# A change to a kernel

A Trainium2 kernel in raw Bass. Each change is traced through the code before it is run; then its result is given, and at the end why.

## The inputs

The reference program's inputs, by name, type and shape:

~~~text
L0_attn_hidden_states: float32 [4, 512, 1024]
L0_attn_Wq: float32 [1024, 1024]
L0_attn_Wk: float32 [1024, 1024]
L0_attn_Wv: float32 [1024, 1024]
L0_attn_Wo: float32 [1024, 1024]
L0_ffn_weight: float32 [1024, 1024]
L0_ffn_bias: float32 [1024]
L0_ffn_gate_w: float32 [8, 1024]
L0_ffn_in_channel_scale: float32 [8, 1024]
L0_ffn_out_channel_scale: float32 [8, 1024]
~~~

## The kernel

This version passes the check below. Parts that the changes do not touch are left out, as marked.

~~~python
from contextlib import ExitStack
import concourse.bass as bass
from concourse import mybir
F32 = mybir.dt.float32
F32R = mybir.dt.float32r
BF16 = mybir.dt.bfloat16
ALU = mybir.AluOpType
ACT = mybir.ActivationFunctionType
AX = mybir.AxisListType
P = 128
BATCH, SEQ, EMBED = 4, 512, 1024
KT = EMBED // P
QT = SEQ // P
# ... lines 14 to 18 left out
STEPS = 2 * 2 * PAIRS
MASK = -1.0e9 / 8.0
PHI, PLO = 0, 1
# ... lines 22 to 26 left out
def raw(ap):
    return ap.bitcast(F32)
def split_matmuls(pe, out, hi_lo_stationary, hi_lo_moving, first=True, final=True):
    (sh, sl), (mh, ml) = hi_lo_stationary, hi_lo_moving
# ... lines 31 to 46 stand in the diff
        moments = sb("ff_moments", [P, 2, 2], F32)
        ln = sb("ff_ln", [P, 7, 2], F32)
        logit_t = sb("ff_logit_t", [2 * EXPERTS, SEQ], F32)
        parts = sb("ff_parts", [P, QT, 2 * EXPERTS], F32)
        route = sb("ff_route", [P, QT, EXPERTS], F32)
        route_e = sb("ff_route_e", [P, QT, EXPERTS], F32)
# ... lines 53 to 60 stand in the diff
        z = keep["z"]
        w_rows = keep["w_stage"]
        w_sign = out_sc[:].rearrange("p a b -> p (a b)").bitcast(BF16).rearrange("p (a n) -> p a n", a=2)
        gate_rows = xs_full[0:EXPERTS, :, :].rearrange("p a b -> p (a b)")
        chan_rows = z
        tr_ps = psum("ff_tr", [P, 2, 4, P])
        small_ps = psum("ff_small", [P, SEQ])
# ... lines 68 to 79 stand in the diff
        gate_mm, gate_sb, gate_tr = sem("ff_gate_mm"), sem("ff_gate_sb"), sem("ff_gate_tr")
        shifted, expd, route_ok, route_tr, route_sb = (sem("ff_shifted"), sem("ff_expd"), sem("ff_route_ok"),
# ... lines 82 to 90 stand in the diff
                slot = X_SLOT[n]
                before = [i for i in range(n) if X_SLOT[i] == slot]
                if before:
                    sp.wait_ge(x_tr, 2 * (before[-1] + 1))
                elif slot >= 3:
# ... lines 96 to 104 stand in the diff
                sp.dma_start(xn_store[j, :, 1, :, :], raw(xn[j][PLO][:])).then_inc(xn_out[j], 16)
            def store_z(n):
                sp.wait_ge(z_add, n + 1)
                sp.dma_start(z_store[n * P:(n + 1) * P, :], z[:, n % 2, :]).then_inc(z_out[n % 2], 16)
# ... lines 109 to 143 stand in the diff
                sp.wait_ge(xn_out[i], 32)
        @block.tensor
        def _(pe):
# ... lines 147 to 153 stand in the diff
            def gate_w_transposes():
                pe.wait_ge(gate_in, 16)
                for k in range(KT):
                    last = pe.transpose(gate_ps[:, k, :], gate_rows[:, k * P:(k + 1) * P], keep["ident"][0:EXPERTS, 0:EXPERTS])
                last.then_inc(gate_w_tr, 1)
# ... lines 159 to 170 stand in the diff
                hi, lo = xn[j % 2]
                pe.wait_ge(x_lo, 8 * (j + 1))
# ... lines 173 to 178 left out
            def gate_transposes(j):
                pe.wait_ge(gate_sb, 2 * j + 1)
                for t in range(QT):
                    last = pe.transpose(small_ps[:, 16 * t:16 * t + 16], logit_t[:, t * P:(t + 1) * P],
                                        keep["ident"][0:2 * EXPERTS, 0:2 * EXPERTS])
                last.then_inc(gate_tr, 1)
# ... lines 185 to 189 left out
            def in_scale(j, k):
                if k == 0:
                    pe.wait_ge(route_sb, j + 1)
                    pe.wait_ge(x_lo, 8 * (j + 1))
                if k >= 2:
                    pe.wait_ge(scaled, KT * j + k - 1)
                pe.matmul(tr_ps[:, k % 2, :, :], keep["chan_in"][:, k * P:(k + 1) * P], route_t[:, j % 2, :],
                          start=True, stop=True).then_inc(sc_mm, 1)
            def ffn(n, ks):
                j, t = divmod(n, QT)
                tok = slice(t * P, (t + 1) * P)
                for k in ks:
                    if k == 0 and n >= 2:
                        pe.wait_ge(z_mul, n - 1)
                    if k % 4 == 0:
                        h = k // 4
                        if 2 * n + h >= 1:
                            pe.wait_ge(osc_sb, 2 * n + h)
                        pe.matmul(osc_ps[:], route_t[:, j % 2, tok], keep["chan_out"][:, h * HALF:(h + 1) * HALF],
                                  start=True, stop=True).then_inc(osc_mm, 1)
                    if t == 0:
                        pe.wait_ge(xs_l, KT * j + k + 1)
                    for part in (xs_hi, xs_lo):
                        for o in range(2):
                            last = pe.matmul(z_ps[n % 2][:, o, :], part[:, k, tok],
                                             keep["sign_t"][:, k, o * HALF:(o + 1) * HALF],
# ... lines 216 to 218 left out
                if ks[-1] == KT - 1:
                    last.then_inc(z_mm, 1)
            pe.wait_ge(ident_copies, 2)
            sign_transposes(0)
            x_transposes(0)
# ... lines 224 to 247 stand in the diff
                for k in range(4):
                    in_scale(j, k + 4)
                    ffn(QT * j, (k,))
                ffn(QT * j, range(4, 7))
                if more:
                    x_transposes(m)
                ffn(QT * j, range(7, KT))
                ffn(QT * j + 1, range(4))
                if more:
                    x_transposes(m + 1)
# ... lines 258 to 267 left out
                if more:
                    gate_transposes(j + 1)
                ffn(QT * j + 2, range(6, KT))
                ffn(QT * j + 3, range(4))
                if more:
                    route_transposes(j + 1)
                for k in range(4, KT):
                    ffn(QT * j + 3, (k,))
                    if more:
                        in_scale(j + 1, k - 4)
# ... lines 278 to 287 stand in the diff
            def chan_high(c):
                act.wait_ge(chan_in_sem, 8 * 16)
                act.activation(keep[("chan_in", "chan_out")[c]][:], chan_rows[:, c, :], ACT.Copy).then_inc(chan_hi, 1)
            def ln_root(n):
                act.wait_ge(ln_var, n // 2 + 1)
                act.activation(ln[:, 1, :], ln[:, 0, :], ACT.Sqrt).then_inc(ln_sqrt, 1)
            def x_high(n):
                j, t = divmod(n, QT)
                tok = slice(t * P, (t + 1) * P)
                if j >= 2 and t == 0:
                    act.wait_ge(xn_out[j % 2], 32)
                    act.wait_ge(gate_mm, j - 1)
# ... lines 300 to 309 stand in the diff
            def parts_copy(j):
                act.wait_ge(gate_tr, j + 1)
                act.activation(parts[:].rearrange("p t e -> p (t e)"), small_ps[:, 0:QT * 2 * EXPERTS], ACT.Copy).then_inc(gate_sb, 1)
                act.wait_ge(shifted, j + 1)
                act.activation(route_e[:], route[:], ACT.Exp).then_inc(expd, 1)
            def route_copy(j):
                act.wait_ge(route_tr, j + 1)
                act.activation(route_t[:, j % 2, :], small_ps[:], ACT.Copy).then_inc(route_sb, 1)
            def xs_high(j, ks):
                for k in ks:
                    act.wait_ge(scaled, KT * j + k + 1)
                    if j >= 1:
                        if k < KT - 1:
                            act.wait_ge(xs_free, (KT - 1) * (j - 1) + k + 1)
                        else:
                            act.wait_ge(z_mm, QT * j)
                    act.activation(xs_hi[:, k, :], xs_full[:, k % 2, :], ACT.Copy).then_inc(xs_h, 1)
            def out_scale(n, h):
                act.wait_ge(osc_mm, 2 * n + h + 1)
                if n >= 1 and h == 0:
                    act.wait_ge(z_mul, n)
# ... lines 331 to 355 stand in the diff
                n = QT * j
                m = n + QT
# ... lines 358 to 363 stand in the diff
                if more:
                    ln_root(m + 2)
                    x_high(m + 1)
                out_scale(n + 1, 1)
                if more:
                    x_high(m + 2)
                out_scale(n + 2, 0)
                if more:
                    x_high(m + 3)
                if m + 4 < BATCH * QT:
# ... lines 374 to 383 left out
                if more:
                    xs_high(j + 1, range(4))
        @block.vector
        def _(dve):
            chain = [0]
            def then(ins):
                chain[0] += 1
                ins.then_inc(ln_a, 1)
# ... lines 392 to 409 stand in the diff
                    dve.wait_ge(x_in[slot], 16 * X_SLOT[:n + t + 1].count(slot))
                    for h in range(2):
                        last = dve.bn_stats(stats[:, t, h, :], x_tile[n + t][:, h * HALF:(h + 1) * HALF])
                then(last)
                for t in range(2):
                    last = dve.bn_aggr(moments[:, t, :], stats[:, t, :, :])
                then(last)
                dve.tensor_scalar(ln[:, 0, :], moments[:, :, 1], LN_EPS, None, ALU.add).then_inc(ln_var, 1)
                dve.wait_ge(ln_sqrt, n // 2 + 1)
                then(dve.reciprocal(ln[:, 2, :], ln[:, 1, :]))
                then(dve.tensor_tensor(ln[:, 3, :], ln[:, 2, :], ln[:, 2, :], ALU.mult))
                then(dve.tensor_tensor(ln[:, 4, :], ln[:, 3, :], ln[:, 0, :], ALU.mult))
                then(dve.tensor_scalar(ln[:, 5, :], ln[:, 4, :], -0.5, 1.5, ALU.mult, ALU.add))
                then(dve.tensor_tensor(ln[:, 6, :], ln[:, 2, :], ln[:, 5, :], ALU.mult))
                for t in range(2):
                    dve.tensor_scalar(x_tile[n + t], x_tile[n + t], moments[:, t, 0:1], ln[:, 6, t:t + 1],
                                      ALU.subtract, ALU.mult).then_inc(normed, 1)
            def x_low(n):
                j, t = divmod(n, QT)
                tok = slice(t * P, (t + 1) * P)
# ... lines 430 to 436 stand in the diff
                then(dve.tensor_tensor(route[:], parts[:, :, 0:EXPERTS], parts[:, :, EXPERTS:2 * EXPERTS], ALU.add))
                then(dve.tensor_reduce(route_m[:, 0, :], route[:], AX.X, ALU.max))
                dve.tensor_tensor(route[:], route[:], route_m[:, 0, :].unsqueeze(2).to_broadcast([P, QT, EXPERTS]),
                                  ALU.subtract).then_inc(shifted, 1)
# ... lines 441 to 450 left out
                for c in (64, 96):
                    dve.tensor_tensor(route4[:, :, c:c + EXPERTS], route[:], raw(route4[:, :, 0:EXPERTS]),
                                      ALU.subtract).then_inc(route_ok, 1)
            def scale(j, ks):
                for k in ks:
                    dve.wait_ge(sc_mm, KT * j + k + 1)
                    if KT * j + k >= 2:
                        dve.wait_ge(xs_l, KT * j + k - 1)
                    dve.tensor_tensor(xs_full[:, k % 2, :], tr_ps[:, k % 2, :, :].rearrange("p a b -> p (a b)"),
                                      xn_full[:, k, :], ALU.mult).then_inc(scaled, 1)
            def z_scale(n):
                dve.wait_ge(z_mm, n + 1)
                dve.wait_ge(osc_sb, 2 * n + 2)
                if n >= 2:
                    dve.wait_ge(z_out[n % 2], 16 * (n // 2))
                dve.tensor_tensor(z[:, n % 2, :].rearrange("p (a b) -> p a b", a=2), z_ps[n % 2][:], out_sc[:],
                                  ALU.mult).then_inc(z_mul, 1)
            dve.wait_ge(idents, 2)
# ... lines 469 to 494 stand in the diff
                m = n + QT
                scale(j, range(4, KT))
                if more:
                    x_low(m)
                z_scale(n)
                if more:
                    layer_norm(m + 2)
                    x_low(m + 1)
                z_scale(n + 1)
                if more:
                    x_low(m + 2)
                    x_low(m + 3)
                if m + 4 < BATCH * QT:
                    layer_norm(m + 4)
                if more:
                    router(j + 1)
                z_scale(n + 2)
                if more:
                    scale(j + 1, range(4))
                z_scale(n + 3)
        @block.gpsimd
        def _(pool):
            def xs_low(j, ks):
# ... lines 518 to 523 stand in the diff
            pool.memset(keep["ident"][:], 0.0).then_inc(idents, 1)
            pool.wait_ge(idents, 1)
            pool.affine_select(out=keep["ident"][:], in_=keep["ident"][:], compare_op=ALU.not_equal, fill=1.0,
                               base=0, pattern=[[-1, P]], channel_multiplier=1).then_inc(idents, 1)
            pool.memset(chan_rows[:], 0.0).then_inc(chan_zero, 1)
            pool.memset(raw(route4[:]), 0.0).then_inc(route_zero, 1)
            pool.memset(keep["causal"][:], 0.0).then_inc(idents, 1)
# ... lines 531 to 536 stand in the diff
                n = QT * j
                xs_low(j, range(4, KT))
                if j >= 1:
# ... lines 540 to 561 stand in the diff
        rotated = [sb(f"at_rotated{c}", [P, SEQ], F32) for c in range(2)]
        v_t = sb("at_v_t", [P, SEQ], F32)
        qk = sb("at_qk", [P, 2, 6, SEQ], F32R)
# ... lines 565 to 575 left out
        wo_part = [[xn[k // 4][part][:].rearrange("p k n -> p (k n)")[:, (k % 4) * EMBED:(k % 4 + 1) * EMBED]
                    for part in (PHI, PLO)] for k in range(KT)]
        att_raw = rope[:].rearrange("p (a b) n -> p a (b n)", a=2)
        x_tile = keep["z"]
        z_tile = turning[:].rearrange("p a b n -> p a (b n)")
        y_tile = [prob[p][:, 0:EMBED] for p in range(2)]
        proj_ps = [psum(f"at_proj{i}", [P, SEQ]) for i in range(2)]
        score_ps = [psum(f"at_score{i}", [P, SEQ]) for i in range(3)]
        pt_ps = [psum(f"at_pt{i}", [P, SEQ]) for i in range(2)]
# ... lines 585 to 594 stand in the diff
        v_copied, v_tr, v_high, v_ready = sem("at_v_copied"), sem("at_v_tr"), sem("at_v_high"), sem("at_v_ready")
        scored, masked, maxed, expd = sem("at_scored"), sem("at_masked"), sem("at_maxed"), sem("at_expd")
        inverted, normed = sem("at_inverted"), sem("at_normed")
        pt_tr, pt_high, pt_ready = sem("at_pt_tr"), sem("at_pt_high"), sem("at_pt_ready")
        pv_done, half_copied, merged = sem("at_pv_done"), sem("at_half_copied"), sem("at_merged")
        att_out = [sem(f"at_att_out{p}") for p in range(2)]
        wo_in, wo_high = [sem(f"at_wo_in{i}") for i in range(3)], sem("at_wo_high")
        wo_low_pool, wo_low_dve = sem("at_wo_low_pool"), sem("at_wo_low_dve")
        att_in, xz_in = [sem(f"at_att_in{p}") for p in range(2)], [sem(f"at_xz_in{p}") for p in range(2)]
# ... lines 604 to 610 stand in the diff
        WO_ON_DVE = (2, 3, 5, 7)
        TILES = BATCH * QT
# ... lines 613 to 617 left out
        def loop(engine, step):
            step(0, 0, 0)
            step(0, 1, 1)
            with engine.Fori(1, STEPS // 2) as i:
                step(i, 2 * i, 0)
# ... lines 623 to 635 stand in the diff
                sp.dma_start(att_store[a], att_t[parity][:]).then_inc(att_out[parity], 16)
            sp.sem_inc(xn_ok, 2 * PAIRS)
            load_weights(1, 1)
            store(0, 0)
            with sp.Fori(2, PAIRS) as idx:
                load_weights(idx, idx)
                store(2 * idx - 3, 1)
                store(2 * idx - 2, 0)
            load_weights(PAIRS, 0)
            for b in range(2):
                sp.wait_ge(projected, 3 * (2 * PAIRS - 2 + b) + 3)
                for part in (PHI, PLO):
                    sp.dma_start(raw(xn[b][part][:]), xn_store[b, :, part, :, :]).then_inc(xn_in, 16)
                sp.wait_ge(xn_in, 32 * (b + 1))
                sp.sem_inc(xn_ok, 1 if b == 0 else 2 * PAIRS - 1)
# ... lines 651 to 656 left out
            def load_wo(k):
                if k < 3:
                    sp.wait_ge(w_ready[k], 2 * PAIRS)
                else:
                    wait_wo(sp, k - 3)
                sp.dma_start(wo_raw[:, k % 3, :], io["wo"][k * P:(k + 1) * P, :]).then_inc(wo_in[k % 3], 16)
            att_view = att_store.rearrange("(f h b) p n -> f b p h n", f=2, h=PAIRS)
            def load_att(n):
                half, b = divmod(n // QT, 2)
                if n % (TILES // 2) == 0:
                    for p in range(2):
                        sp.wait_ge(att_out[p], 16 * PAIRS * (half + 1))
                if n >= 2:
                    sp.wait_ge(att_split, n - 1)
                tok = slice((n % QT) * P, (n % QT + 1) * P)
# ... lines 672 to 676 left out
            def load_xz(n):
                if n >= 2:
                    sp.wait_ge(y_add, n - 1)
                sp.dma_start(x_tile[:, n % 2, :], io["x"][tile_rows(n), :]).then_inc(xz_in[n % 2], 16)
                sp.dma_start(z_tile[:, n % 2, :], z_store[tile_rows(n), :]).then_inc(xz_in[n % 2], 16)
# ... lines 682 to 689 left out
            for p in range(2):
                sp.wait_ge(keep["z_out"][p], 16 * (TILES // 2))
# ... lines 692 to 709 left out
        def _(pe):
            def project(i, s, b, m, ks=range(KT)):
                bank = (0, 1, 0)[m]
                if ks[0] == 0:
                    if b == 0:
                        pe.wait_ge(w_ready[m], i + 1)
                    if m == 0:
                        pe.wait_ge(xn_ok, s + 1)
# ... lines 718 to 722 left out
                for k in ks:
                    last = split_matmuls(pe, proj_ps[bank][:], (w_hi[m][:, k, :], w_lo[m][:, k, :]), (hi[:, k, :], lo[:, k, :]),
                                         first=(k == 0), final=(k == KT - 1))
                if ks[-1] == KT - 1:
                    last.then_inc(projected, 1)
            def v_transposes(s):
                pe.wait_ge(rot_read, 2 * s + 2)
                pe.wait_ge(v_copied, s + 1)
                for t in range(QT):
                    last = pe.transpose(proj_ps[1][:, t * P:(t + 1) * P], v_t[:, t * P:(t + 1) * P], keep["ident"][:])
                last.then_inc(v_tr, 1)
# ... lines 734 to 739 stand in the diff
                    for t, col in tiles:
                        width = (t + 1) * P
# ... lines 742 to 774 left out
            def step(i, s, b):
# ... lines 776 to 786 left out
                if later(s, 1):
# ... lines 788 to 790 left out
                if later(s, 1):
                    prob_transposes(2 * s - 2, 0, (2,))
                project(i, s, b, 2, range(KT - 3, KT))
# ... lines 794 to 801 stand in the diff
                    if first:
                        wait_wo(pe, k)
                    cols = slice(o * HALF, (o + 1) * HALF)
                    last = split_matmuls(pe, y_ps[p][o][:], (w_hi[p][:, k, :], w_lo[p][:, k, :]),
                                         (wo_part[k][PHI][:, cols], wo_part[k][PLO][:, cols]), first=(k == 0), final=(k == KT - 1))
                if o == 1 and ks[-1] == KT - 1:
# ... lines 808 to 843 left out
        def _(act):
            def weights_high(idx, m):
                act.wait_ge(w_in[m], 16 * idx + 16)
                if not isinstance(idx, int) or idx >= 1:
                    act.wait_ge(projected, 3 * (2 * idx - 1) + m + 1)
                act.activation(w_hi[m][:], w_raw[m], ACT.Copy).then_inc(w_high, 1)
# ... lines 850 to 862 left out
            def v_copy(s):
# ... lines 864 to 866 left out
                act.activation(v_t[:], proj_ps[0][:], ACT.Copy).then_inc(v_copied, 1)
            def v_hi(a, parity):
# ... lines 869 to 871 left out
                act.activation(v_hl[parity][:, :, 0:4:3, :], proj_ps[1][:].rearrange("p (t h d) -> p t h d", t=QT, h=2),
                               ACT.Copy).then_inc(v_high, 1)
# ... lines 874 to 884 left out
            def pt_hi_parts(n, h, uses=(0, 1, 2)):
                for u in uses:
# ... lines 887 to 889 left out
                    act.activation(pt_hi[h][:, 512 * u:512 * u + PT_WIDTH[u]], pt_ps[u % 2][:, 0:PT_WIDTH[u]],
                                   ACT.Copy).then_inc(pt_high, 1)
            def copy_low_half(n, h):
# ... lines 893 to 895 left out
                act.activation(low_half[pair_rows[h], :], out_ps[pair_rows[1 - h], :], ACT.Copy).then_inc(half_copied, 1)
            def wo_hi(k):
                act.wait_ge(wo_in[k % 3], 16 * (k // 3 + 1))
                act.wait_ge(projected, 3 * (STEPS - 1 + k // 4))
                act.activation(wo_part[k][PHI], wo_raw[:, k % 3, :], ACT.Copy).then_inc(wo_high, 1)
            def att_hi(n, p):
# ... lines 902 to 906 left out
                act.activation(w_hi[p][:].rearrange("p k n -> p (k n)"), att_raw[:, p, :], ACT.Copy).then_inc(att_high, 1)
# ... lines 908 to 937 left out
            def next_weights(i, m):
                weights_high(i + 1, m)
            def output_weights(i, m):
# ... lines 941 to 943 left out
                elif m == 1:
                    wo_hi(2)
# ... lines 946 to 953 stand in the diff
                step(i, 2 * i, 0, next_weights)
# ... lines 955 to 980 left out
        def _(dve):
# ... lines 982 to 998 left out
            def v_low(a, parity):
                dve.wait_ge(v_high, a + 1)
                dve.tensor_tensor(v_hl[parity][:, :, 1:3, :], proj_ps[1][:].rearrange("p (t h d) -> p t h d", t=QT, h=2),
                                  raw(v_hl[parity][:, :, 0:4:3, :]), ALU.subtract).then_inc(v_ready, 1)
# ... lines 1003 to 1023 left out
            def pt_low_parts(n, h, uses=(0, 1, 2)):
                for u in uses:
                    dve.wait_ge(pt_high, 3 * n + u + 1)
                    cols = slice(512 * u, 512 * u + PT_WIDTH[u])
                    dve.tensor_tensor(pt_lo[h][:, cols], pt_ps[u % 2][:, 0:PT_WIDTH[u]], raw(pt_hi[h][:, cols]),
                                      ALU.subtract).then_inc(pt_ready, 1)
            def merge(a, n, h, parity):
# ... lines 1031 to 1033 left out
                rows = pair_rows[h]
                dve.tensor_tensor(att_t[parity][rows, :], out_ps[rows, :], low_half[rows, :], ALU.add).then_inc(merged, 1)
            def step(i, s, b):
# ... lines 1037 to 1048 left out
                if later(s, 1):
# ... lines 1050 to 1053 left out
                    normalise(2 * s - 1, 1)
                k_low(s, b)
# ... lines 1056 to 1069 stand in the diff
                dve.wait_ge(wo_high, k + 1)
                dve.tensor_tensor(wo_part[k][PLO], wo_raw[:, k % 3, :], raw(wo_part[k][PHI]), ALU.subtract).then_inc(wo_low_dve, 1)
            def gate(n, p):
                dve.wait_ge(y_mm, n + 1)
                dve.wait_ge(silu_done, n + 1)
                if later(n, 2):
                    dve.wait_ge(y_out[p], 8 * (n - p))
                elif n == 0:
# ... lines 1078 to 1082 left out
                dve.tensor_tensor(y_tile[p], y_tile[p], x_tile[:, p, :], ALU.add).then_inc(y_add, 1)
# ... lines 1084 to 1105 left out
        def _(pool):
            def rotate(s, c):
                pool.wait_ge(rot_read, 2 * s + c + 1)
                pool.tensor_tensor(swapped[c][:], swapped[c][:], rope[:, 2 * c + 1, :], ALU.mult).then_inc(rot_a, 1)
# ... lines 1110 to 1113 left out
            def weights_low(idx, m):
                pool.wait_ge(w_high, 3 * idx + m + 1)
                pool.tensor_tensor(w_lo[m][:], w_raw[m], raw(w_hi[m][:]), ALU.subtract).then_inc(w_ready[m], 1)
            def wo_lo(k):
                pool.wait_ge(wo_high, k + 1)
                pool.tensor_tensor(wo_part[k][PLO], wo_raw[:, k % 3, :], raw(wo_part[k][PHI]), ALU.subtract).then_inc(wo_low_pool, 1)
            def att_lo(n, p):
                pool.wait_ge(att_high, n + 1)
                pool.tensor_tensor(w_lo[p][:].rearrange("p k n -> p (k n)"), att_raw[:, p, :],
                                   raw(w_hi[p][:]).rearrange("p k n -> p (k n)"), ALU.subtract).then_inc(att_split, 1)
            def step(i, s, b, last=False):
# ... lines 1125 to 1127 left out
                elif b == 1:
# ... lines 1129 to 1131 left out
                    wo_lo(1)
                    att_lo(0, 0)
# ... lines 1134 to 1144 stand in the diff
            with pool.Fori(1, STEPS // 2 - 1) as i:
                step(i, 2 * i, 0)
# ... lines 1147 to 1156 left out
def later(count, least):
    return not isinstance(count, int) or count >= least
def build(nc, x, wq, wk, wv, wo, weight, bias, gate_w, in_scale, out_scale, rope, out):
    io = {"x": x.rearrange("b s e -> (b s) e"), "wq": wq, "wk": wk, "wv": wv, "wo": wo, "weight": weight, "bias": bias,
          "gate_w": gate_w, "in_scale": in_scale, "out_scale": out_scale, "rope": rope}
    xn_store = nc.dram_tensor("xn_store", (2, P, 2, KT, SEQ), F32, kind="Internal").ap()
    z_store = nc.dram_tensor("z_store", (BATCH * SEQ, EMBED), F32, kind="Internal").ap()
    att_store = nc.dram_tensor("att_store", (STEPS, P, SEQ), F32, kind="Internal").ap()
# ... lines 1165 to 1177 stand in the diff
                keep["chan_in"] = sb(with_ffn, "chan_in", [P, EMBED], F32R)
# ... lines 1179 to 1186 stand in the diff
    import numpy as np
    inv_freq = (np.float32(1.0) / np.float32(10000.0) ** (np.arange(0, HEAD_DIM, 2, dtype=np.float32) / np.float32(HEAD_DIM))).astype(np.float32)
    angle = (np.arange(SEQ, dtype=np.float32)[None, :] * inv_freq[:, None]).astype(np.float32)
# ... lines 1190 to 1192 left out
def kernel(**inputs):
# ... lines 1194 to 1203 left out
    rope = rope_table()
# ... lines 1205 to 1210 left out
~~~

## The check

Each version is built for the chip and then run in the instruction-level simulator with its race detector on. The run must end, and the outputs must be finite and agree with the reference within bounds. A version can fail by a data race, a semaphore race, a deadlock, NaN or inf, wrong values, a read of memory that it has not written, or a refusal by the build. The simulator fills memory that was never written with NaN and refuses most reads of bytes that still belong to an earlier tile.

## Change 1, to the kernel above

~~~diff
--- before.py
+++ after.py
@@ -31,16 +31,15 @@
     pe.matmul(out, sh, mh, start=first, stop=False)
     pe.matmul(out, sh, ml, start=False, stop=False)
     return pe.matmul(out, sl, mh, start=False, stop=final)
-def ffn_block(nc, io, keep, xn, xn_store, z_store):
+def ffn_block(nc, block, io, keep, xn, xn_store, z_store):
     with ExitStack() as ctx:
         def sb(name, shape, dt):
             return ctx.enter_context(nc.sbuf_tensor(name, shape, dt))
         def psum(name, shape, dt=F32):
             return ctx.enter_context(nc.psum_tensor(name, shape, dt))
-        def sem(name):
-            return ctx.enter_context(nc.semaphore(name))
-        x_tiles = sb("ff_x", [P, 3, EMBED], F32)
-        X_SLOT = (0, 1, 2, 0, 1, 2, 3, 4, 0, 5, 1, 2, 0, 3, 4, 5)
+        sem = keep["sem"]
+        x_tiles, xn_full, xs_full = keep["x_tiles"], keep["xn_full"], keep["xs_full"]
+        X_SLOT = (0, 1, 2, 5, 0, 1, 2, 5, 3, 4, 0, 1, 2, 5, 3, 4)
         x_slots = [x_tiles[:, i, :] for i in range(3)] + [keep["w_stage"][:, i, :] for i in range(3)]
         x_tile = [x_slots[slot] for slot in X_SLOT]
         stats = sb("ff_stats", [P, 2, 2, 6], F32)
@@ -53,8 +52,6 @@
         route_m = sb("ff_route_m", [P, 3, QT], F32)
         route4 = sb("ff_route4", [P, QT, P], F32R)
         route_t = sb("ff_route_t", [P, 2, SEQ], F32R)
-        xn_full = sb("ff_xn_full", [P, KT, SEQ], F32)
-        xs_full = sb("ff_xs_full", [P, 2, SEQ], F32)
         xs_hi = sb("ff_xs_hi", [P, KT, SEQ], F32R)
         xs_lo = sb("ff_xs_lo", [P, KT, SEQ], F32R)
         out_sc = sb("ff_out_sc", [P, 2, HALF], F32)
@@ -68,12 +65,15 @@
         z_ps = [psum(f"ff_z_ps{i}", [P, 2, HALF]) for i in range(2)]
         osc_ps = psum("ff_osc_ps", [P, HALF])
         sign_ps = [z_ps[i][:, 0, :].bitcast(BF16).rearrange("p (k n) -> p k n", k=KT) for i in range(2)]
+        def x_bank(n, b):
+            return z_ps[b][:, 1, :].rearrange("p (k n) -> p k n", k=4) if n in (1, 3) else tr_ps[:, b, :, :]
         gate_ps = osc_ps[:, 0:KT * EXPERTS].rearrange("p (k e) -> p k e", k=KT)
-        w_in = [sem(f"ff_w_in{i}") for i in range(3)]
+        w_in = [sem(f"ff_w_in{i}") for i in range(2)]
         bias_in, chan_in_sem, gate_in = sem("ff_bias_in"), sem("ff_chan_in"), sem("ff_gate_in")
         chan_zero, idents, ident_copies = sem("ff_chan_zero"), sem("ff_idents"), sem("ff_ident_copies")
-        signed, sign_tr, sign_copied = sem("ff_signed"), sem("ff_sign_tr"), sem("ff_sign_copied")
+        signed, sign_tr, sign_copied = sem("ff_signed"), sem("ff_sign_tr"), [sem(f"ff_sign_copied{i}") for i in range(2)]
         gate_w_tr, gate_w_hi, chan_hi, tables = sem("ff_gate_w_tr"), sem("ff_gate_w_hi"), sem("ff_chan_hi"), sem("ff_tables")
+        chan_lo = sem("ff_chan_lo")
         x_in = [sem(f"ff_x_in{i}") for i in range(6)]
         ln_a, ln_var, ln_sqrt, normed = sem("ff_ln_a"), sem("ff_ln_var"), sem("ff_ln_sqrt"), sem("ff_normed")
         x_tr, x_hi, x_lo, xn_out = sem("ff_x_tr"), sem("ff_x_hi"), sem("ff_x_lo"), [sem(f"ff_xn_out{i}") for i in range(2)]
@@ -82,9 +82,8 @@
                                                        sem("ff_route_tr"), sem("ff_route_sb"))
         route_zero = sem("ff_route_zero")
         sc_mm, scaled, xs_h, xs_l, xs_free = sem("ff_sc_mm"), sem("ff_scaled"), sem("ff_xs_h"), sem("ff_xs_l"), sem("ff_xs_free")
-        z_mm, osc_mm, osc_sb, z_mul, z_add = sem("ff_z_mm"), sem("ff_osc_mm"), sem("ff_osc_sb"), sem("ff_z_mul"), sem("ff_z_add")
+        z_mm, osc_mm, osc_sb, z_mul, z_add = sem("ff_z_mm"), sem("ff_osc_mm"), sem("ff_osc_sb"), sem("ff_z_mul"), keep["z_add"]
         z_out = keep["z_out"]
-        block = ctx.enter_context(nc.Block())
         @block.sync
         def _(sp):
             def load(n):
@@ -96,9 +95,9 @@
                     sp.wait_ge(signed, KT)
                 sp.dma_start(x_tile[n], io["x"][n * P:(n + 1) * P, :]).then_inc(x_in[slot], 16)
             def load_rows(t):
-                if t >= 3:
-                    sp.wait_ge(signed, t - 2)
-                sp.dma_start(w_rows[:, t % 3, :], io["weight"][t * P:(t + 1) * P, :]).then_inc(w_in[t % 3], 16)
+                if t >= 2:
+                    sp.wait_ge(signed, t - 1)
+                sp.dma_start(w_rows[:, t % 2, :], io["weight"][t * P:(t + 1) * P, :]).then_inc(w_in[t % 2], 16)
             def store_xn(j):
                 sp.wait_ge(x_lo, 8 * (j + 1))
                 sp.dma_start(xn_store[j, :, 0, :, :], raw(xn[j][PHI][:])).then_inc(xn_out[j], 16)
@@ -109,35 +108,40 @@
             load(0)
             load(1)
             load_rows(0)
+            load(2)
+            load(3)
             load_rows(1)
-            load(2)
             sp.dma_start(gate_rows, io["gate_w"]).then_inc(gate_in, 16)
-            load_rows(2)
-            load(3)
-            load_rows(3)
             sp.wait_ge(chan_zero, 1)
             for c, table in enumerate((io["in_scale"], io["out_scale"])):
                 for r in range(4):
                     sp.dma_start(chan_rows[32 * r:32 * r + EXPERTS, c, :], table).then_inc(chan_in_sem, 16)
+            load_rows(2)
+            load_rows(3)
+            load(4)
+            load(5)
             for t in range(4, KT):
                 load_rows(t)
             sp.dma_start(keep["bias"][:], io["bias"].rearrange("(a n) -> a n", a=1).to_broadcast([P, EMBED])).then_inc(bias_in, 16)
-            for n in range(4, 10):
+            for n in range(6, 10):
                 load(n)
             for j in range(BATCH):
                 if j < 2:
                     store_xn(j)
                 store_z(QT * j)
-                for n in ((10,), (12, 13), (), ())[j]:
+                for n in ((10,), (14,), (), ())[j]:
                     load(n)
                 store_z(QT * j + 1)
-                for n in ((11,), (14, 15), (), ())[j]:
+                for n in ((11, 12, 13), (15,), (), ())[j]:
                     load(n)
                 if j == 2:
                     sp.wait_ge(x_tr, 2 * BATCH * QT)
                     for m, w in enumerate(("wq", "wk", "wv")):
                         rows = w_rows[:, m, :].rearrange("p (k n) -> p k n", k=KT)
                         sp.dma_start(rows, io[w].rearrange("(k p) n -> p k n", p=P)[:, :, 0:P]).then_inc(keep["w_in"][m], 16)
+                if j == BATCH - 1:
+                    sp.wait_ge(xs_l, BATCH * KT)
+                    sp.dma_start(keep["rope"][:], io["rope"].rearrange("c p n -> p c n")).then_inc(keep["rope_in"], 16)
                 store_z(QT * j + 2)
                 store_z(QT * j + 3)
             for i in range(2):
@@ -147,7 +151,7 @@
             def sign_transposes(t):
                 pe.wait_ge(signed, t + 1)
                 if t >= 2:
-                    pe.wait_ge(sign_copied, t - 1)
+                    pe.wait_ge(sign_copied[t % 2], t // 2)
                 for k in range(KT):
                     last = pe.transpose(sign_ps[t % 2][:, k, :], w_sign[:, t % 2, k * P:(k + 1) * P], keep["ident_bf"][:])
                 last.then_inc(sign_tr, 1)
@@ -159,12 +163,14 @@
             def x_transposes(n):
                 pe.wait_ge(normed, n + 1)
                 for b in range(2):
-                    if n >= 1:
+                    if n >= QT:
                         pe.wait_ge(x_lo, 2 * (n - 1) + b + 1)
+                    elif n >= 2:
+                        pe.wait_ge(x_lo, 2 * (n - 2) + b + 1)
                     if n >= QT and n % QT == 0:
                         pe.wait_ge(scaled, KT * (n // QT))
                     for k in range(4):
-                        last = pe.transpose(tr_ps[:, b, k, :], x_tile[n][:, (4 * b + k) * P:(4 * b + k + 1) * P],
+                        last = pe.transpose(x_bank(n, b)[:, k, :], x_tile[n][:, (4 * b + k) * P:(4 * b + k + 1) * P],
                                             keep["ident"][:])
                     last.then_inc(x_tr, 1)
             def gate(j):
@@ -224,24 +230,26 @@
             sign_transposes(1)
             x_transposes(1)
             gate_w_transposes()
+            x_transposes(2)
+            x_transposes(3)
             sign_transposes(2)
-            x_transposes(2)
-            sign_transposes(3)
-            x_transposes(3)
             pe.wait_ge(tables, 1)
             gate(0)
+            sign_transposes(3)
+            gate_transposes(0)
             sign_transposes(4)
-            gate_transposes(0)
             sign_transposes(5)
             route_transposes(0)
-            sign_transposes(6)
-            pe.wait_ge(tables, 5)
+            pe.wait_ge(chan_hi, 2)
+            pe.wait_ge(chan_lo, 4)
             in_scale(0, 0)
             in_scale(0, 1)
-            sign_transposes(7)
+            sign_transposes(6)
             in_scale(0, 2)
             in_scale(0, 3)
-            pe.wait_ge(sign_copied, KT)
+            sign_transposes(7)
+            for i in range(2):
+                pe.wait_ge(sign_copied[i], KT // 2)
             for j in range(BATCH):
                 more = j + 1 < BATCH
                 m = QT * (j + 1)
@@ -278,10 +286,13 @@
         @block.scalar
         def _(act):
             def sign(t):
-                act.wait_ge(w_in[t % 3], 16 * (t // 3 + 1))
+                act.wait_ge(w_in[t % 2], 16 * (t // 2 + 1))
                 if t >= 2:
                     act.wait_ge(sign_tr, t - 1)
-                act.activation(w_sign[:, t % 2, :], w_rows[:, t % 3, :], ACT.Sign).then_inc(signed, 1)
+                act.activation(w_sign[:, t % 2, :], w_rows[:, t % 2, :], ACT.Sign).then_inc(signed, 1)
+            def sign_copy(t):
+                act.wait_ge(sign_tr, t + 1)
+                act.activation(keep["sign_t"][:, :, t * P:(t + 1) * P], sign_ps[t % 2], ACT.Copy).then_inc(sign_copied[0], 1)
             def gate_w_high():
                 act.wait_ge(gate_w_tr, 1)
                 act.activation(keep["gate_t"][:, :, 0:EXPERTS], gate_ps, ACT.Copy).then_inc(gate_w_hi, 1)
@@ -300,10 +311,10 @@
                 for b in range(2):
                     ks = slice(4 * b, 4 * b + 4)
                     act.wait_ge(x_tr, 2 * n + b + 1)
-                    act.activation(xn[j % 2][PHI][:, ks, tok], tr_ps[:, b, :, :], ACT.Copy)
+                    act.activation(xn[j % 2][PHI][:, ks, tok], x_bank(n, b), ACT.Copy)
                     if j >= 1 and t == 0:
                         act.wait_ge(scaled, KT * j)
-                    act.activation(xn_full[:, ks, tok], tr_ps[:, b, :, :], ACT.Copy).then_inc(x_hi, 1)
+                    act.activation(xn_full[:, ks, tok], x_bank(n, b), ACT.Copy).then_inc(x_hi, 1)
             def gate_copy(j):
                 act.wait_ge(gate_mm, j + 1)
                 act.activation(logit_t[:], small_ps[0:2 * EXPERTS, :], ACT.Copy).then_inc(gate_sb, 1)
@@ -331,25 +342,29 @@
                 act.activation(out_sc[:, h, :], osc_ps[:], ACT.Copy).then_inc(osc_sb, 1)
             ln_root(0)
             sign(0)
+            sign(1)
             x_high(0)
-            sign(1)
+            ln_root(2)
             x_high(1)
-            ln_root(2)
+            sign_copy(0)
+            gate_w_high()
             sign(2)
-            gate_w_high()
-            sign(3)
             x_high(2)
             x_high(3)
-            sign(4)
-            gate_copy(0)
-            sign(5)
             chan_high(0)
             chan_high(1)
+            sign_copy(2)
+            sign(3)
+            ln_root(4)
+            gate_copy(0)
+            sign(4)
+            sign(5)
             parts_copy(0)
+            sign_copy(4)
             sign(6)
             route_copy(0)
             sign(7)
-            ln_root(4)
+            sign_copy(6)
             xs_high(0, range(4))
             for j in range(BATCH):
                 more = j + 1 < BATCH
@@ -358,6 +373,13 @@
                 out_scale(n, 0)
                 xs_high(j, range(4, KT))
                 out_scale(n, 1)
+                if not more:
+                    act.wait_ge(scaled, BATCH * KT)
+                    act.wait_ge(x_tr, 2 * BATCH * QT)
+                    for m in range(3):
+                        act.wait_ge(keep["w_in"][m], 16)
+                        act.activation(keep["w_hi"][m][:].rearrange("p k n -> p (k n)"), w_rows[:, m, :], ACT.Copy)\
+                           .then_inc(keep["w_high"], 1)
                 if more:
                     x_high(m)
                 out_scale(n + 1, 0)
@@ -392,18 +414,11 @@
                 dve.wait_ge(ln_a, chain[0])
             def sign_copy(t):
                 dve.wait_ge(sign_tr, t + 1)
-                dve.tensor_copy(keep["sign_t"][:, :, t * P:(t + 1) * P], sign_ps[t % 2]).then_inc(sign_copied, 1)
+                dve.tensor_copy(keep["sign_t"][:, :, t * P:(t + 1) * P], sign_ps[t % 2]).then_inc(sign_copied[1], 1)
             def gate_w_low():
                 dve.wait_ge(gate_w_hi, 1)
                 dve.tensor_tensor(keep["gate_t"][:, :, EXPERTS:2 * EXPERTS], gate_ps,
                                   raw(keep["gate_t"][:, :, 0:EXPERTS]), ALU.subtract).then_inc(tables, 1)
-            def chan_low(c):
-                name = ("chan_in", "chan_out")[c]
-                dve.wait_ge(chan_hi, c + 1)
-                for r in (1, 3):
-                    rows = slice(32 * r, 32 * r + 32)
-                    dve.tensor_tensor(keep[name][rows, :], chan_rows[rows, c, :], raw(keep[name][rows, :]),
-                                      ALU.subtract).then_inc(tables, 1)
             def layer_norm(n):
                 for t in range(2):
                     slot = X_SLOT[n + t]
@@ -430,7 +445,7 @@
                 for b in range(2):
                     dve.wait_ge(x_hi, 2 * n + b + 1)
                     ks = slice(4 * b, 4 * b + 4)
-                    dve.tensor_tensor(xn[j % 2][PLO][:, ks, tok], tr_ps[:, b, :, :], raw(xn[j % 2][PHI][:, ks, tok]),
+                    dve.tensor_tensor(xn[j % 2][PLO][:, ks, tok], x_bank(n, b), raw(xn[j % 2][PHI][:, ks, tok]),
                                       ALU.subtract).then_inc(x_lo, 1)
             def router(j):
                 dve.wait_ge(gate_sb, 2 * j + 2)
@@ -469,26 +484,20 @@
             dve.tensor_copy(keep["ident_r"][:], keep["ident"][:]).then_inc(ident_copies, 1)
             dve.tensor_copy(keep["ident_bf"][:], keep["ident"][:]).then_inc(ident_copies, 1)
             layer_norm(0)
-            sign_copy(0)
+            layer_norm(2)
             x_low(0)
+            x_low(1)
             sign_copy(1)
-            x_low(1)
-            layer_norm(2)
             gate_w_low()
-            sign_copy(2)
             x_low(2)
+            x_low(3)
+            layer_norm(4)
             sign_copy(3)
-            x_low(3)
-            sign_copy(4)
-            chan_low(0)
             router(0)
-            chan_low(1)
+            scale(0, range(2))
             sign_copy(5)
-            sign_copy(6)
-            layer_norm(4)
-            scale(0, range(2))
+            scale(0, range(2, 4))
             sign_copy(7)
-            scale(0, range(2, 4))
             for j in range(BATCH):
                 more = j + 1 < BATCH
                 n = QT * j
@@ -518,6 +527,13 @@
                 for k in ks:
                     pool.wait_ge(xs_h, KT * j + k + 1)
                     pool.tensor_tensor(xs_lo[:, k, :], xs_full[:, k % 2, :], raw(xs_hi[:, k, :]), ALU.subtract).then_inc(xs_l, 1)
+            def chan_low(c):
+                name = ("chan_in", "chan_out")[c]
+                pool.wait_ge(chan_hi, c + 1)
+                for r in (1, 3):
+                    rows = slice(32 * r, 32 * r + 32)
+                    pool.tensor_tensor(keep[name][rows, :], chan_rows[rows, c, :], raw(keep[name][rows, :]),
+                                      ALU.subtract).then_inc(chan_lo, 1)
             def z_bias(n):
                 pool.wait_ge(z_mul, n + 1)
                 pool.tensor_tensor(z[:, n % 2, :], z[:, n % 2, :], keep["bias"][:], ALU.add).then_inc(z_add, 1)
@@ -531,6 +547,8 @@
             pool.wait_ge(idents, 3)
             pool.affine_select(out=keep["causal"][:], in_=keep["causal"][:], compare_op=ALU.is_ge, fill=MASK,
                                base=0, pattern=[[-1, P]], channel_multiplier=1).then_inc(idents, 1)
+            chan_low(0)
+            chan_low(1)
             xs_low(0, range(4))
             pool.wait_ge(bias_in, 16)
             for j in range(BATCH):
@@ -540,22 +558,25 @@
                     z_bias(n - 1)
                 for t in range(3):
                     z_bias(n + t)
+                    if j == BATCH - 1:
+                        pool.wait_ge(keep["w_high"], t + 1)
+                        pool.tensor_tensor(keep["w_lo"][t][:].rearrange("p k n -> p (k n)"), w_rows[:, t, :],
+                                           raw(keep["w_hi"][t][:]).rearrange("p k n -> p (k n)"), ALU.subtract)\
+                            .then_inc(keep["w_ready"][t], 1)
                 if j + 1 < BATCH:
                     xs_low(j + 1, range(4))
                 else:
                     z_bias(n + 3)
-def attention_block(nc, io, keep, xn, xn_store, z_store, att_store, out):
+def attention_block(nc, block, io, keep, xn, xn_store, z_store, att_store, out):
     with ExitStack() as ctx:
         def sb(name, shape, dt):
             return ctx.enter_context(nc.sbuf_tensor(name, shape, dt))
         def psum(name, shape):
             return ctx.enter_context(nc.psum_tensor(name, shape, F32))
-        def sem(name):
-            return ctx.enter_context(nc.semaphore(name))
+        sem = keep["sem"]
         w_raw = [keep["w_stage"][:, m, :].rearrange("p (k n) -> p k n", k=KT) for m in range(3)]
-        w_hi = [sb(f"at_w_hi{m}", [P, KT, P], F32R) for m in range(3)]
-        w_lo = [sb(f"at_w_lo{m}", [P, KT, P], F32R) for m in range(3)]
-        rope = sb("at_rope", [P, 4, SEQ], F32)
+        w_hi, w_lo = keep["w_hi"], keep["w_lo"]
+        rope = keep["rope"]
         turning = sb("at_turning", [P, 2, 2, SEQ], F32)
         swapped = [turning[:, 0, c, :] for c in range(2)]
         turned = [turning[:, 1, c, :] for c in range(2)]
@@ -585,10 +606,9 @@
         out_ps = psum("at_out", [P, SEQ])
         y_ps = [proj_ps, score_ps[0:2]]
         w_in = keep["w_in"]
-        w_high, w_ready = sem("at_w_high"), [sem(f"at_w_ready{m}") for m in range(3)]
-        rope_in, xn_in, xn_ok = sem("at_rope_in"), sem("at_xn_in"), sem("at_xn_ok")
+        w_high, w_ready, rope_in = keep["w_high"], keep["w_ready"], keep["rope_in"]
+        xn_in, xn_ok = sem("at_xn_in"), sem("at_xn_ok")
         zeroed = sem("at_zeroed")
-        w_first = sem("at_w_first")
         projected = sem("at_projected")
         rot_read, rot_a, rot_b, rot_done = sem("at_rot_read"), sem("at_rot_a"), sem("at_rot_b"), sem("at_rot_done")
         high_done, qk_ready = sem("at_high_done"), sem("at_qk_ready")
@@ -604,7 +624,6 @@
         att_high, att_split, y_mm = sem("at_att_high"), sem("at_att_split"), sem("at_y_mm")
         silu_done, y_mul, y_add = sem("at_silu_done"), sem("at_y_mul"), sem("at_y_add")
         y_out = [sem(f"at_y_out{p}") for p in range(2)]
-        block = ctx.enter_context(nc.Block())
         w_dram = [io[w].rearrange("(k p) n -> p k n", p=P) for w in ("wq", "wk", "wv")]
         pair_rows = (slice(0, HEAD_DIM), slice(HEAD_DIM, 2 * HEAD_DIM))
         swap_mask = [i ^ 1 for i in range(32)]
@@ -623,13 +642,10 @@
                 step(i, 2 * i + 1, 1)
         @block.sync
         def _(sp):
-            sp.dma_start(rope[:], io["rope"].rearrange("c p n -> p c n")).then_inc(rope_in, 16)
             def load_weights(idx, pair):
                 for m in range(3):
                     if not isinstance(idx, int) or idx >= 1:
                         sp.wait_ge(w_ready[m], idx)
-                        if isinstance(idx, int) and idx == 1:
-                            sp.wait_ge(w_first, m + 1)
                     sp.dma_start(w_raw[m], w_dram[m][:, :, bass.ts(pair, P)]).then_inc(w_in[m], 16)
             def store(a, parity):
                 sp.wait_ge(merged, 2 * a + 2)
@@ -734,6 +750,8 @@
             def scores(a, h, parity):
                 n = 2 * a + h
                 pe.wait_ge(qk_ready, 2 * a + 2)
+                if not later(a, 2):
+                    pe.wait_ge(zeroed, 4)
                 for bank, tiles in enumerate(SCORE_BANKS):
                     if later(n, 1):
                         pe.wait_ge(expd, 3 * (n - 1) + bank + 1)
@@ -794,8 +812,6 @@
                 if later(s, 1):
                     values(s - 1, 2 * s - 2, 0, 1 - b)
                     prob_transposes(2 * s - 1, 1, (0, 1))
-            pe.wait_ge(zeroed, 4)
-            pe.wait_ge(w_first, 3)
             loop(pe, step)
             def output(n, p, o, ks, first=False, final=False):
                 for k in ks:
@@ -946,8 +962,6 @@
                     wo_hi(3)
                 elif m == 4:
                     att_hi(0, 0)
-            for m in range(3):
-                weights_high(0, m)
             step(0, 0, 0, next_weights)
             step(0, 1, 1, next_weights)
             with act.Fori(1, STEPS // 2 - 1) as i:
@@ -1056,14 +1070,10 @@
                 if later(s, 1):
                     pt_low_parts(2 * s - 1, 1, (0, 1))
                     merge(s - 1, 2 * s - 2, 0, 1 - b)
+            dve.wait_ge(keep["z_add"], BATCH * QT)
             for p in range(2):
                 dve.memset(raw(k_l0[p][0][HEAD_DIM:P, :]), 0.0).then_inc(zeroed, 1)
                 dve.memset(raw(k_l0[p][1][0:HEAD_DIM, :]), 0.0).then_inc(zeroed, 1)
-            for m in range(3):
-                dve.wait_ge(w_high, m + 1)
-                half = slice(KT // 2, KT)
-                dve.tensor_tensor(w_lo[m][:, half, :], w_raw[m][:, half, :], raw(w_hi[m][:, half, :]), ALU.subtract)\
-                   .then_inc(w_first, 1)
             dve.wait_ge(rope_in, 16)
             loop(dve, step)
             def wo_lo(k):
@@ -1134,11 +1144,6 @@
                 elif b == 1:
                     weights_low(i + 1, 1)
                     weights_low(i + 1, 2)
-            for m in range(3):
-                pool.wait_ge(w_high, m + 1)
-                half = slice(0, KT // 2)
-                pool.tensor_tensor(w_lo[m][:, half, :], w_raw[m][:, half, :], raw(w_hi[m][:, half, :]), ALU.subtract)\
-                    .then_inc(w_ready[m], 1)
             pool.wait_ge(rope_in, 16)
             step(0, 0, 0)
             step(0, 1, 1)
@@ -1165,13 +1170,25 @@
     with ExitStack() as whole:
         def sb(ctx, name, shape, dt):
             return ctx.enter_context(nc.sbuf_tensor(name, shape, dt))
-        keep = {"ident": sb(whole, "ident", [P, P], F32), "ident_r": sb(whole, "ident_r", [P, P], F32R),
+        def sem(name):
+            return whole.enter_context(nc.semaphore(name))
+        block = whole.enter_context(nc.Block())
+        keep = {"sem": sem, "ident": sb(whole, "ident", [P, P], F32), "ident_r": sb(whole, "ident_r", [P, P], F32R),
                 "ident_bf": sb(whole, "ident_bf", [P, P], BF16), "causal": sb(whole, "causal", [P, P], F32)}
         with ExitStack() as with_xn:
             keep["w_stage"] = sb(with_xn, "w_stage", [P, 3, EMBED], F32)
             keep["z"] = sb(with_xn, "z", [P, 2, EMBED], F32)
-            keep["z_out"] = [with_xn.enter_context(nc.semaphore(f"z_out{i}")) for i in range(2)]
-            keep["w_in"] = [with_xn.enter_context(nc.semaphore(f"w_in{m}")) for m in range(3)]
+            with ExitStack() as early:
+                keep["xn_full"] = sb(early, "xn_full", [P, KT, SEQ], F32)
+                keep["x_tiles"] = sb(early, "x_tiles", [P, 3, EMBED], F32)
+                keep["xs_full"] = sb(early, "xs_full", [P, 2, SEQ], F32)
+            keep["w_hi"] = [sb(with_xn, f"w_hi{m}", [P, KT, P], F32R) for m in range(3)]
+            keep["w_lo"] = [sb(with_xn, f"w_lo{m}", [P, KT, P], F32R) for m in range(3)]
+            keep["rope"] = sb(with_xn, "rope_table", [P, 4, SEQ], F32)
+            keep["z_out"] = [sem(f"z_out{i}") for i in range(2)]
+            keep["w_in"] = [sem(f"w_in{m}") for m in range(3)]
+            keep["w_high"], keep["w_ready"] = sem("w_high"), [sem(f"w_ready{m}") for m in range(3)]
+            keep["rope_in"], keep["z_add"] = sem("rope_in"), sem("z_add")
             xn = [[sb(with_xn, f"xn{b}_{part}", [P, KT, SEQ], F32R) for part in ("hi", "lo")] for b in range(2)]
             with ExitStack() as with_ffn:
                 keep["sign_t"] = sb(with_ffn, "sign_t", [P, KT, EMBED], F32R)
@@ -1179,8 +1196,8 @@
                 keep["chan_out"] = sb(with_ffn, "chan_out", [P, EMBED], F32R)
                 keep["gate_t"] = sb(with_ffn, "gate_t", [P, KT, 2 * EXPERTS], F32R)
                 keep["bias"] = sb(with_ffn, "bias", [P, EMBED], F32)
-                ffn_block(nc, io, keep, xn, xn_store, z_store)
-            attention_block(nc, io, keep, xn, xn_store, z_store, att_store, out.rearrange("b s e -> (b s) e"))
+                ffn_block(nc, block, io, keep, xn, xn_store, z_store)
+            attention_block(nc, block, io, keep, xn, xn_store, z_store, att_store, out.rearrange("b s e -> (b s) e"))
 _INS = ['L0_attn_hidden_states', 'L0_attn_Wq', 'L0_attn_Wk', 'L0_attn_Wv', 'L0_attn_Wo', 'L0_ffn_weight', 'L0_ffn_bias',
         'L0_ffn_gate_w', 'L0_ffn_in_channel_scale', 'L0_ffn_out_channel_scale']
 def rope_table():
~~~

### Trace

1. The hunks, in order.
- `ffn_block` takes `block`; `sem` comes from `keep`. `x_tiles`, `xn_full` and `xs_full` come from `keep`. `X_SLOT` becomes `(0, 1, 2, 5, 0, 1, 2, 5, 3, 4, ...)`.
- `x_bank(n, b)` is new: tiles 1 and 3 use the second half of `z_ps[b]`. `w_in` falls to two semaphores, `sign_copied` becomes a pair, `chan_lo` is new.
- `load_rows` uses two row slots instead of three, and its wait moves from `signed >= t - 2` to `signed >= t - 1`.
- The SP prologue is reordered: `load(2)` and `load(3)` now stand before `load_rows(1)`. Later loads move, and the rope load moves into the FFN at j = 3.
- The PE, ACT, DVE and Pool prologues are reordered; even sign copies go to ACT and `chan_low` to Pool.
- ACT and Pool make the first weight split at j = 3. The attention block loses that split, `w_first` and its own `Block`.
- `build` opens one Block, and closes an `early` stack whose 32 KiB the weight splits and rope take over.

2. Space. `xn_full` is 8 x 512 x 4 = 16384 bytes, `x_tiles` 3 x 1024 x 4 = 12288 and `xs_full` 2 x 512 x 4 = 4096, in all 32768 per partition. The successors are six tensors of 4096 bytes plus rope at 4 x 512 x 4 = 8192, in all 32768. The FFN had the first set before, and attention had the second. If the freed bytes are taken again in stack order, neither peak grows. The semaphores of both blocks now live together. Many names are printed; the total is not formed here.

3. Overlay under stack order. `w_hi` lies on the first 12288 bytes of `xn_full`, `w_lo[0]` on its last 4096, `w_lo[1]` and `w_lo[2]` on x slots 0 and 1, and rope on x slot 2 and `xs_full`. Is a late reader overwritten? ACT waits `scaled >= 32` and `x_tr >= 32` before writing `w_hi`, so DVE has read `xn_full` and PE has read the x tiles. Pool writes `w_lo` after `w_high`, which follows those waits. SP waits `xs_l >= 32` before rope, so the last `xs_low` has finished with `xs_full`, and its `x_tr >= 32` wait at j = 2 covers slot 2. These orders close. Whether the builder accepts a handle used after its stack has closed is not shown.

4. PSUM banks of tiles 1 and 3. `z_ps[b]` is [P, 2, 512] fp32, 4096 bytes, so `z_ps[b][:, 1, :]` fills its second 2 KiB half and `sign_ps[b]` lies in the first. Does tile 3 overwrite tile 1 before it is read? For n = 3, b = 0, PE waits `x_lo >= 2 * 1 + 0 + 1 = 3`, and `x_low(1)` makes the third increment after reading that bank. For b = 1 it waits for 4. For n = 2 the waits are 1 and 2, made by `x_low(0)`. For n = 4 the rule returns to 2 x 3 + b + 1 = 7 and 8. The second halves are free of tile 3 by then. The bank reuse closes.

5. Row loads. `load_rows(2)` writes `w_rows` slot 0 after `signed >= 1`, so `sign(0)` has read it. `load_rows(7)` writes slot 1 after `signed >= 6`, so `sign(5)` has read it. The sign waits are `16 * (t // 2 + 1)`: t = 0 gives 16, t = 3 gives 32, t = 7 gives 64, which match the transfers on each semaphore. This piece closes.

6. Now x loads against row slots. Slots 3 to 5 are the three parts of `w_stage`, and rows now use only 3 and 4, so slot 5 is free early. Was the guard in `load` changed with that? The printed body is
`before = [i for i in range(n) if X_SLOT[i] == slot]`, `if before: sp.wait_ge(x_tr, 2 * (before[-1] + 1))`, `elif slot >= 3:`,
and the next line, the first context line of the hunk at 96, is `sp.wait_ge(signed, KT)`. No hunk alters any of these lines.
Evaluation for the first loads:
- n = 0, slot 0: `before` empty, slot below 3, no wait.
- n = 1 and n = 2, slots 1 and 2: the same.
- n = 3, slot 5: the entries before it are 0, 1, 2, so `before` is empty; slot 5 >= 3, so SP waits `signed >= 8`.

7. Can `signed` reach 8 while SP stands there? The SP program is `load(0)`, `load(1)`, `load_rows(0)`, `load(2)`, `load(3)`, `load_rows(1)`. Only `sign(t)` on ACT increments `signed`, once per t, for t = 0..7.
`sign(0)` needs `w_in[0] >= 16`, given by `load_rows(0)`, so `signed` reaches 1.
`sign(1)` waits `act.wait_ge(w_in[1], 16)`. The sole first source of that is `load_rows(1)`, which stands after `load(3)` in the SP stream. An engine takes its own instruction stream in order, and the wait is on the issuing sequencer, so `load_rows(1)` is never issued. `signed` stays at 1.

8. Does another engine supply rows or raise `signed`? The row transfer is written only in `load_rows`, called only from the SP body. ACT issues `ln_root(0)`, `sign(0)`, `sign(1)` and stops at the last. DVE does `layer_norm(0)`, then `layer_norm(2)` wants `x_in[5] >= 16` for tile 3, which the blocked `load(3)` should give. PE passes `sign_transposes(0)` and `x_transposes(0)`, then stops in `sign_transposes(1)` at `signed >= 2`. Pool stops in `chan_low(0)` at `chan_hi >= 1`. All five engines are blocked.

9. Was the old order free of this? The old table gave n = 3 slot 0, so `load(3)` waited `x_tr >= 2`. The first n with a fresh slot of 3 or more was n = 6, and its load stood after every `load_rows`. The same guard was therefore satisfiable. The new table puts a fresh high slot at n = 3, before seven of the row loads.

10. Remaining places, briefly. `chan_low` on Pool reads SBUF only, and PE waits `chan_lo >= 4`, two increments for each of two tables. The even and odd halves of `sign_copied` give 4 each, matching `KT // 2`. DVE waits `z_add >= 16` before the attention memsets, and `z_bias` supplies 16. None of this relieves the stop at the start.

11. Weighing. The cycle SP `signed >= 8`, then `load_rows(1)`, then ACT `sign(1)`, then `signed` holds on every schedule and is met after a handful of instructions. The accesses before it (x tiles 0 to 2, row tile 0, the Pool constants, the first transposes) show no unordered pair in the printed lines. A refusal of the closed `early` handles or the single Block is only possible and rests on unseen builder rules. The forecast is a deadlock: SP waits in `load(3)` for signs of rows it has not yet loaded.

Verdict before the run: it deadlocks (chance of passing: 3 in 100).

### Result

The version deadlocked.

~~~text
DeadlockException: Deadlock detected!
simulate(): machine quiescent with 72 timeline(s) still parked — deadlock:
  core 0 I-1228: parked on SemWait { wait: SyncWait { sync_type: semaphore, id: 112, ant_name: Some("ff_w_in1"), wait_mode: sem_ge_imm, wait_value: Some(16), wait_reg: None }, receive_overhead_ns: 8 }
  core 0 I-1623: parked on SemWait { wait: SyncWait { sync_type: semaphore, id: 133, ant_name: Some("ff_x_in5"), wait_mode: sem_ge_imm, wait_value: Some(16), wait_reg: None }, receive_overhead_ns: 7 }
[cut]
~~~

## Trying a fix

Steps 6 and 7 found it: I-1228 is parked on ff_w_in1 at 16, I-1623 on ff_x_in5 at 16; the message is cut after these. The guard must cover row slots 3 and 4 only, leaving slot 5 unguarded; both new orders then stand.

~~~diff
--- before.py
+++ after.py
@@ -92,5 +92,5 @@
                 if before:
                     sp.wait_ge(x_tr, 2 * (before[-1] + 1))
-                elif slot >= 3:
+                elif slot in (3, 4):
                     sp.wait_ge(signed, KT)
                 sp.dma_start(x_tile[n], io["x"][n * P:(n + 1) * P, :]).then_inc(x_in[slot], 16)
~~~

load(3) now issues at once into slot 5, which no row load touches, and load_rows(1) follows. load(8) and load(9) still wait for all eight signs, after the last load_rows. Reused slots keep their x_tr waits, and the later prologue waits trace through. The remaining risk is a race at the merged block boundary, hidden until now behind left-out lines; the printed waits there appear to close. Chance of passing: 83 in 100.

The patched version failed with a data race.

~~~text
RaceCondition: Serialization hazard (Pool instruction with Q7 core 2 reading SBUF partitions 32-47 then Pool instruction with Q7 core 0 reading SBUF partitions 32-47): the earlier instruction is Pool instruction #11 and engine Pool is only synchronized with Pool instructions through #10 when the current instruction issues; two Q7 cores both reading, or both writing, the same 16 SBUF partitions at the same time can corrupt data and hang the Pool engine (seen on trn2 hardware). Make the Pool engine wait for the earlier instruction's completion before it issues the current one.
Earlier instruction:
I-2103 :  PL TensorScalarAffineSelect out=[dt.float32@causal_set:[[128, 128], [1, 128]]] in=[R[Pool_val_-856790232_2104], dt.float32@causal_set:[[128, 128], [1, 128]]] base=0 pattern=[[-1, 128]] channel_multiplier=1 compare_op=AluOpType.is_ge fill_value=nan  update:S[ff_idents]++1
[cut]
~~~

### A second try, on top of the first

The deadlock is gone and the slot guard stands; a fault that it hid now shows. The message, cut at its end, names I-2103, the affine_select on keep["causal"] that makes the fourth ff_idents increment: Pool is synchronized only through #10, and that is #11. It spans 128 partitions, so core 2 serves 32-47. Change 1 put chan_low(0) behind it on Pool; at r = 1 its operands start at partition 32, so core 0 serves 32-47. Its wait, chan_hi >= 1, comes through SP and ACT from the earlier chan_rows memset and does not cover the select. Pool needs to wait idents >= 4 before chan_low(0), which keeps the split on Pool. The return to full spans in xs_low(0, range(4)) is already ordered: xs_h follows scaled, sc_mm and PE's chan_lo >= 4.

~~~diff
--- before.py
+++ after.py
@@ -548,4 +548,5 @@
             pool.affine_select(out=keep["causal"][:], in_=keep["causal"][:], compare_op=ALU.is_ge, fill=MASK,
                                base=0, pattern=[[-1, P]], channel_multiplier=1).then_inc(idents, 1)
+            pool.wait_ge(idents, 4)
             chan_low(0)
             chan_low(1)
~~~

The four printed Pool instructions on idents supply exactly 4, and the select waits only for 3, so the new wait can be met and puts its completion before chan_low(0). The four chan_low instructions start at 32 or 96 and give equal partitions to equal cores. No semaphore or space is added. What remains is a hidden fault later, most likely where the former block boundary was, in left-out attention lines. Chance of passing: 80 in 100.

The patched version passed the check.

The pass bears out both faults: the slot guard ends the deadlock and the wait for `idents` the race; the patched version was not run on a chip. The patch cures both and keeps the new loading order and the split on Pool. It gives up only a possible overlap of the causal `affine_select` with `chan_low(0)`. The first try said that the later prologue waits trace through. That was too wide: the missing wait on the causal select stood in Pool's printed prologue. The merged block boundary, which both forecasts suspected, raised no fault.

## Why change 1 failed

The deadlock's rule comes from the code: a wait must not need an increment that depends on a later instruction of the waiting queue. A chip would hang too, since the Trainium skill page "Debugging Trainium Hangs" names unsatisfiable semaphore waits as a cause of hangs. This was not run on a chip.

The second fault has its own rule. A Pool compute instruction counts its Q7 cores from the start partition of the operand, and a core may begin its share of the next instruction while another core is still at work on the previous one. Two neighbouring Pool instructions that start at different partitions can so put two cores on the same 16 partitions, both reading or both writing, which is a real hazard on trn2. Where they do, with both cores reading or both writing there, and nothing else orders them, the later one needs a wait on the earlier one's completion.

Before the change `chan_low` ran on DVE. Pool went from the select on `keep["causal"]` to `xs_low`, and both span 128 partitions from partition 0, so each core kept its own partitions.

The trace in hindsight. The forecast was right about the first fault. Steps 6 and 7 decided it, and the stops of ACT and DVE in step 8 match the message. The counts of step 9 hold.

Step 10 looked at `chan_low` on Pool for its memory and for the count of `chan_lo`, but did not ask which partitions its operands start at, or which Pool instruction stands in front of it. The deadlock hid the race that follows from this, since Pool had not passed `chan_low(0)` when the run stopped.

Steps 2 and 3 assumed stack order of allocation, which the printed lines do not show. Their open doubts about the semaphore total and about handles used after `early` closes are settled as far as the check goes: the patched version was built and passed.

To carry over. When a slot table or the order of DMA issues changes, evaluate each load's guard with the new slot numbers, and check that every count it waits for can be reached without anything issued later on that same queue. When work on part of the partitions moves to Pool, compare its start partition with those of the Pool instructions around it. Where two different cores then fall on the same 16 partitions, look for a wait that orders the later instruction after the earlier one's completion.
